# A change to a kernel

A Trainium2 kernel in raw Bass. Each change is traced through the code before it is run; then its result is given, and at the end why.

## The inputs

From the reference program:

~~~python
kernel_name = 'mk_sandwich_d1_jaxref_r8_8b87e7'
~~~

The reference program's inputs, by name, type and shape:

~~~text
L0_attn_hidden_states: float32 [2, 512, 512]
L0_attn_Wq_a: float32 [512, 192]
L0_attn_q_a_ln_w: float32 [192]
L0_attn_Wq_b: float32 [192, 6144]
L0_attn_Wkv_a: float32 [512, 128]
L0_attn_kv_a_ln_w: float32 [64]
L0_attn_Wkv_b: float32 [64, 8192]
L0_attn_Wo: float32 [4096, 512]
L0_ffn_w1q: float32 [1376, 128]
L0_ffn_a1: float32 [2, 512]
L0_ffn_b1: float32 [1376, 2]
L0_ffn_w3q: float32 [1376, 128]
L0_ffn_a3: float32 [2, 512]
L0_ffn_b3: float32 [1376, 2]
L0_ffn_w2q: float32 [512, 344]
L0_ffn_a2: float32 [2, 1376]
L0_ffn_b2: float32 [512, 2]
~~~

## The kernel

This version passes the check below. Parts that the changes do not touch are left out, as marked.

~~~python
import concourse.bass as bass
from concourse import mybir
import numpy as np
F32 = mybir.dt.float32
F32R = mybir.dt.float32r
ALU = mybir.AluOpType
ACT = mybir.ActivationFunctionType
AX = mybir.AxisListType
P = 128
BATCH, SEQ, D = 2, 512, 512
TOK = BATCH * SEQ
TB = TOK // P
QB = SEQ // P
DC = D // P
H, PAIRS = 32, 16
RQ, RKV = 192, 64
NOPE, ROPE, VD = 128, 64, 128
HR = ROPE // 2
LAT = RQ + RKV + ROPE
SCALE = float(NOPE + ROPE) ** -0.5
LN_EPS, RMS_EPS = 1e-5, 1e-6
BIG = 3.0e38
XB = 5
GATE, UP = (5, 6, 0), (7, 2, 1)
YB = (4, 5, 6)
TQ = (XB, 4)
UNITS = 2 * QB
RING = (0, 1, 2, 0, 1, 2, 0, 1, 2, 0, 1, 2, 0, 1, 2, 1)
BACK = [next(d for d in range(1, 17) if RING[k - d] == RING[k]) for k in range(16)]
PU = BATCH * UNITS
HID, RANK = 1376, 2
FOLD = 4
W2C = HID // FOLD
RT = (W2C + P - 1) // P
RROWS = [min(P, W2C - P * r) for r in range(RT)]
SQ_COLS = 2 * 2 * P + 2 * RKV + 2 * 2 * ROPE
SV_COLS = 2 * RKV + 2 * D
LORA_SCALE = 0.5
CST_BYTES = 4 * (3 * SEQ + 8)
# ... lines 40 to 42 left out
    def __init__(self, nc, start, end):
        self.nc, self.at, self.end = nc, start, end
    def take(self, name, shape, dt=F32):
        t = self.nc.alloc_sbuf_tensor_at(name, shape, dt, offset=self.at)
        self.at += (4 * int(np.prod(shape[1:])) + 31) // 32 * 32
        assert self.at <= self.end, (name, self.at, self.end)
        return t
def build(nc, x_d, wa_d, lnw_d, cst_d, kcs_d, sq_d, sv_d, w13_d, bs_d, a13_d, a2_d, w2_d, b2_d, out_d):
    rinv_d = nc.dram_tensor("rinv_scratch", [2, QB, P], F32, kind="Internal").ap()
    wvo_d = nc.dram_tensor("wvo_scratch", [PAIRS, P, D], F32, kind="Internal").ap()
# ... lines 53 to 65 left out
    att = Map(nc, late, top)
# ... lines 67 to 75 left out
    sv = att.take("sv", [P, SV_COLS])
# ... lines 77 to 79 left out
    qrot = att.take("qrot", [P, 2, SEQ])
    qswp = att.take("qswp", [P, 2, SEQ])
    ss = att.take("ss", [P, 3, SEQ])
    pr = att.take("pr", [P, 4, SEQ])
    rsb = att.take("rsb", [P, SEQ])
    vs = att.take("vs", [P, D])
    att.at += 32
    pt = att.take("pt", [P, 2, 2, QB, SEQ])
    r8 = qswp[0:2 * QB, 0, 0:P]
    negmax = small[:, 0:8]
    rsum = small[:, 8:24]
    rinv = small[:, 24:32]
    fir = Map(nc, start + 4 * P + 32 + CST_BYTES, late)
    xa = fir.take("xa", [P, TB, D])
    xn = fir.take("xn", [P, TB, D])
    xt_hi = fir.take("xt_hi", [P, 4, DC, P], F32R)
# ... lines 96 to 148 left out
    bank = [nc.alloc_psum_tensor(f"bank{i}", [P, 512], F32) for i in range(8)]
    def slot(q):
        return (15, 14, 13, 12, 11, 10, 5, 4, 3, 2, 9, 8, 7, 6, 1, 0)[q]
    def absorbed(w):
        return bank[6 if isinstance(w, int) and w == 0 else XB]
    def product(t):
        return t % 2 if t else 6
    def sems(phase, words):
        return Semaphores((n, nc.alloc_semaphore(f"{phase}_{n}")) for n in words.split())
    f = sems("first", """eps_set table_set stats_made_raw ident_zero ident_made wa_in lnw_in cst_in kcs_in stats_made std_made rstd_made xn_made
        x_turned xt_hi_made xt_split wa_hi_made wa_split lat_made squares_summed std_rms_made rstd_rms_made
        q_scaled q_doubled qn_made krot_parts kvn_made qk_turned qk_hi_made qk_split""")
    rope = lambda k: sq[:, SQ_COLS - 4 * ROPE:SQ_COLS].rearrange("p (k h n) -> p k h n", k=2, h=2)[:, k]
    x_in = [nc.alloc_semaphore(f"x_in{t}") for t in range(TB)]
    a = sems("attention", """sq_in sv_in wq_made wq_hi_made wq_split rope_hi_made rope_lo_made rope_split q_made q_rotated pe_added qt_hi_made qt_split
        s_made s_masked exp_made p_turned p_moved o_made rinv_made r_made r_moved r_out r_in o_scaled
        wvo_made wvo_moved wvo_out""")
    c = sems("projection", """xn2_made wv_in0 wv_in1 wv_in2 wv_copied wv_hi_made wv_split o_hi_made o_split o_used x1_in w13_in bs_in a13_in
        dve_step std1_made z_made std2_made fold_made dots_raw dots_made lt_zero y_turned xt2_moved lp_hi_made lp_split""")
    g = sems("forward", """wd_in b2_in a2_in w_hi_made w_split xf_hi_made xf_split bs_hi_made bs_split bs_fixed wd_hi_made wd_split
# ... lines 169 to 174 left out
    with block:
        @block.sync
        def _(sp):
# ... lines 178 to 181 left out
            sp.dma_start(lnw[:, :], lnw_d).then_inc(f.lnw_in, 16)
            sp.dma_start(kcs[:, :, :, :], kcs_d).then_inc(f.kcs_in, 16)
            for t in range(4, TB):
                sp.dma_start(xa[:, t, :], xb[t]).then_inc(x_in[t], 16)
            sp.dma_start(sq[:, :], sq_d[0]).then_inc(a.sq_in, 16)
            sp.dma_start(cst[:, :], cst_d).then_inc(f.cst_in, 16)
            sp.dma_start(sv[:, :], sv_d[0]).then_inc(a.sv_in, 16)
            def send_r(m):
                sp.wait_ge(a.r_moved, m + 1)
                sp.dma_start(rinv_d.rearrange("h i q -> (h i) q"), r8).then_inc(a.r_out, 16)
                sp.wait_ge(a.r_out, 16 * (m + 1))
                for h in range(2):
                    sp.dma_start(rsb[RKV * h:RKV * (h + 1), :].rearrange("p (o n) -> p o n", o=1),
                                 rinv_d[h:h + 1].rearrange("h i q -> h (i q)").unsqueeze(0).to_broadcast([RKV, 1, SEQ]))\
                      .then_inc(a.r_in, 16)
            def load_sq(p):
                sp.wait_ge(a.wq_split, p)
                sp.wait_ge(a.rope_split, p)
                sp.dma_start(sq[:, :], sq_d[p]).then_inc(a.sq_in, 16)
            def load_sv(p):
                sp.wait_ge(a.wvo_made, p)
                sp.dma_start(sv[:, :], sv_d[p]).then_inc(a.sv_in, 16)
            def store_wvo(p):
                sp.wait_ge(a.wvo_moved, p + 1)
                sp.dma_start(wvo_d[p], vs[:, :]).then_inc(a.wvo_out, 16)
            load_sq(1)
            load_sq(2)
            send_r(0)
            load_sv(1)
            store_wvo(0)
            for p in range(1, PAIRS - 2):
                send_r(2 * p - 1)
                load_sq(p + 2)
                send_r(2 * p)
                load_sv(p + 1)
                store_wvo(p)
            send_r(2 * PAIRS - 5)
            send_r(2 * PAIRS - 4)
            load_sv(PAIRS - 1)
            store_wvo(PAIRS - 2)
            send_r(2 * PAIRS - 3)
            sp.wait_ge(a.q_made, 4 * PAIRS)
            for k in range(PAIRS // 2):
                if k == 3:
                    send_r(2 * PAIRS - 2)
                if k == 4:
                    store_wvo(PAIRS - 1)
                if k >= 3:
                    sp.wait_ge(c.wv_split, 2 * (k - 2))
                if k == PAIRS // 2 - 1:
                    send_r(2 * PAIRS - 1)
                    sp.wait_ge(a.wvo_out, 16 * PAIRS)
                sp.dma_start(wv_raw[:, k % 3, :, :], wvo_d[2 * k:2 * k + 2].rearrange("a p n -> p a n"))\
                  .then_inc((c.wv_in0, c.wv_in1, c.wv_in2)[k % 3], 16)
            sp.wait_ge(a.o_scaled, 2 * PAIRS)
            sp.dma_start(x1[:, :, :], xb.rearrange("t p d -> p t d")).then_inc(c.x1_in, 16)
            sp.wait_ge(c.wv_split, PAIRS)
            sp.dma_start(a13[:, :, :], a13_d).then_inc(c.a13_in, 16)
# ... lines 240 to 252 left out
        def _(pool):
# ... lines 254 to 261 left out
            def add_rotated(gi, h):
                pool.wait_ge(a.q_rotated, gi + 1)
                nc.gpsimd.tensor_tensor(qrot[RKV:P, h, :], qrot[RKV:P, h, :], qswp[RKV:P, h, :], ALU.add)\
                  .then_inc(a.pe_added, 1)
            def query_lo(gi, b, h, added):
                pool.wait_ge(a.pe_added, added)
                pool.wait_ge(a.qt_hi_made, gi + 1)
                nc.gpsimd.tensor_tensor(qt_lo[:, b, h, :], qrot[:, h, :], qt_hi[:, b, h, :].bitcast(F32), ALU.subtract)\
                  .then_inc(a.qt_split, 1)
            def rope_lo(w):
                pool.wait_ge(a.rope_hi_made, w + 1)
                nc.gpsimd.tensor_tensor(w1_lo[:, :, RKV:P], rope(0), w1_hi[:, :, RKV:P].bitcast(F32), ALU.subtract)\
                  .then_inc(a.rope_lo_made, 1)
                pool.wait_ge(a.rope_lo_made, w + 1)
                nc.gpsimd.tensor_tensor(w2[64:P, :, RKV:P], rope(1)[64:P], w2[64:P, :, RKV:P].bitcast(F32), ALU.subtract)\
                  .then_inc(a.rope_split, 1)
                pool.wait_ge(a.rope_split, w + 1)
            def body(p, last=False):
                for b in (1,) if last else (1, 0):
                    for h in range(2):
                        gi = 4 * p + (2 if b else 4) + h
                        pool.wait_ge(a.qt_split, gi)
                        add_rotated(gi, h)
                        if b and h == 0 and not last:
                            pool.wait_ge(a.pe_added, gi + 1)
                            rope_lo(p + 1)
                        query_lo(gi, b, h, gi + 1)
# ... lines 289 to 309 left out
            for hf in range(2):
                for r in range(RT):
                    n = RROWS[r]
                    for k in range(1, FOLD):
# ... lines 314 to 317 left out
                        nc.gpsimd.tensor_tensor(fs[0:n, hf, r, :], gu[0:n, at(0), :] if k == 1 else fs[0:n, hf, r, :],
                                                gu[0:n, at(k), :], ALU.add).then_inc(g.fold_added, 1)
        @block.scalar
        def _(act):
            def lat_view(t):
                return bank[2 + t % 2]
            def weights_hi(w, first=False):
                act.wait_ge(a.wq_made, w + 1)
                if not first:
                    act.wait_ge(a.q_made, 4 * w)
                pv = absorbed(w)[:, 0:4 * RKV].rearrange("p (k h n) -> p k h n", k=2, h=2)
                nc.scalar.activation(w1_hi[:, :, RKV:P], rope(0), ACT.Copy)
                nc.scalar.activation(w2[:, :, RKV:P], rope(1), ACT.Copy).then_inc(a.rope_hi_made, 1)
                nc.scalar.activation(w1_hi[:, :, 0:RKV], pv[:, 0], ACT.Copy)
                nc.scalar.activation(w2[:, :, 0:RKV], pv[:, 1], ACT.Copy).then_inc(a.wq_hi_made, 1)
            def query_hi(gi, b, h, s_done=None):
                act.wait_ge(a.pe_added, gi + 1)
                if s_done is not None:
                    act.wait_ge(a.s_made, s_done)
                nc.scalar.activation(qt_hi[:, b, h, :], qrot[:, h, :], ACT.Copy).then_inc(a.qt_hi_made, 1)
            def exponent(U, k, s_first=False, old=None):
                n = P * (k % QB + 1)
                act.wait_ge(a.s_masked, U + 1)
                if not s_first:
                    act.wait_ge(a.p_turned, U - 3)
                if old is not None:
                    act.wait_ge(a.rinv_made, old)
                nc.scalar.activation(pr[:, k % 4, 0:n], ss[:, RING[k], 0:n], ACT.Exp, bias=negmax[:, k % 8:k % 8 + 1],
                                     scale=-1.0, accum_out=rsum[:, k:k + 1]).then_inc(a.exp_made, 1)
            def move_p(U, k, old=None):
                i, h, b = k % QB, k // QB % 2, k // UNITS
                act.wait_ge(a.p_turned, U + 1)
                if old is not None:
                    act.wait_ge(a.o_made, old)
                nc.scalar.activation(pt[:, b, h, 0:i + 1, i * P:(i + 1) * P],
                                     bank[2 + k % 2][:, 0:(i + 1) * P].rearrange("p (j q) -> p j q", q=P),
                                     ACT.Copy).then_inc(a.p_moved, 1)
            def move_r(m, turned=None, first=False):
                act.wait_ge(a.r_made, m + 1)
                if turned is not None:
                    act.wait_ge(a.p_turned, turned)
                if not first:
                    act.wait_ge(a.o_scaled, m)
                nc.scalar.activation(r8, bank[2][0:2 * QB, 3 * P:], ACT.Copy).then_inc(a.r_moved, 1)
            def split_weights(q):
                act.wait_ge((c.wv_in0, c.wv_in1, c.wv_in2)[q // 2 % 3], 16 * (q // 6 + 1))
                nc.scalar.activation(wv[:, slot(q), 0, :], wv_raw[:, q // 2 % 3, q % 2, :], ACT.Copy)\
                  .then_inc(c.wv_hi_made, 1)
            def split_output(t, hh):
                if t:
                    act.wait_ge(c.o_used, 2 * t + hh - 1)
                if hh:
                    act.wait_ge(a.o_scaled, 2 * PAIRS - (1 if t < QB else 0))
                nc.scalar.activation(o_s[:, hh, 0, :, :], ot[:, t, 8 * hh:8 * hh + 8, :], ACT.Copy)\
                  .then_inc(c.o_hi_made, 1)
            def lora_hi(u):
                act.wait_ge(c.y_turned, u + 1)
                nc.scalar.activation(lx[:, u * P:(u + 1) * P], bank[4][:, 0:P], ACT.Copy,
                                     scale=cst[:, 3 * SEQ:3 * SEQ + 1]).then_inc(c.lp_hi_made, 1)
            def second_deviation(u):
                act.wait_ge(c.dve_step, 9 * u + 7)
                nc.scalar.activation(st2[:, 8:9], st2[:, 7:8], ACT.Sqrt, bias=eps_ln).then_inc(c.std2_made, 1)
            def normalise_sum(u):
                act.wait_ge(c.dve_step, 9 * u + 9)
                if u:
                    act.wait_ge(c.dots_made, u)
                nc.scalar.activation(xn2[:, :], x1[:, u, :], ACT.Identity, scale=st2[:, 11:12],
                                     bias=st2[:, 12:13]).then_inc(c.xn2_made, 1)
            def move_turned(u):
                act.wait_ge(c.y_turned, u + 1)
                nc.scalar.activation(xft[:, u * P:(u + 1) * P], bank[4][:, P:2 * P], ACT.Copy).then_inc(c.xt2_moved, 1)
            def body(p, first=False, last=False):
                for k in range(PU):
                    if last and k == 6:
                        split_output(0, 0)
                    if last and k in (13, 14):
                        if k == 13:
                            act.wait_ge(a.o_made, 2 * PAIRS - 1)
                        split_weights(k - 7)
                    if k == 0 and not first:
                        move_r(2 * p - 1, PU * p + 1)
                    if k == UNITS:
                        move_r(2 * p, PU * p + UNITS + 1, first)
                    move_p(PU * p + k, k, 2 * p - 1 + k // UNITS if k % UNITS == 0 and not first else None)
                    n = k + 2
                    if n < PU:
                        exponent(PU * p + n, n, first and n < 4, 2 * p if n == UNITS and not first else None)
                    elif not last:
                        exponent(PU * p + n, n - PU, False, 2 * p + 1 if n == PU else None)
                    if k == (2 if first else 1) and not last:
                        weights_hi(p + 1)
                    if k in ((2, 4) if first else (1, 4)):
                        h = k // 4
                        query_hi(4 * p + 2 + h, 1, h, None if first else PU * (p - 1) + UNITS + QB * (h + 1))
                    if k in (9, 12) and not last:
                        h = k // 12
                        query_hi(4 * p + 4 + h, 0, h, PU * p + QB * (h + 1))
                    if k == 10:
                        act.wait_ge(a.wvo_made, p + 1)
                        if not first:
                            act.wait_ge(a.wvo_out, 16 * p)
                        nc.scalar.activation(vs[:, :], bank[XB][:, :], ACT.Copy).then_inc(a.wvo_moved, 1)
            act.wait_ge(f.eps_set, 1)
            nc.scalar.activation(eps[:, 2:3], eps_ln, ACT.Sqrt).then_inc(f.table_set, 1)
            def deviation(t):
                act.wait_ge(f.stats_made, t + 1)
                nc.scalar.activation(st1[:, t, 8:9], st1[:, t, 7:8], ACT.Sqrt, bias=eps_ln).then_inc(f.std_made, 1)
            deviation(0)
            for t in range(TB + 4):
                if 0 <= t - 3 < TB:
                    u = t - 3
                    act.wait_ge(f.lat_made, u + 1)
                    nc.scalar.activation(sqj[:, 0, :], lat_view(u)[:, 0:RQ], ACT.Square, scale=RQ ** -0.5,
                                         accum_out=st1[:, u, 10:11]).then_inc(f.squares_summed, 1)
                    nc.scalar.activation(sqj[:, 1, 0:RKV], lat_view(u)[:, RQ:RQ + RKV], ACT.Square, scale=RKV ** -0.5,
                                         accum_out=st1[:, u, 11:12]).then_inc(f.squares_summed, 1)
                    act.wait_ge(f.squares_summed, 2 * (u + 1))
                    nc.scalar.activation(st1[:, u, 12:14], st1[:, u, 10:12], ACT.Sqrt, bias=eps_rms)\
                      .then_inc(f.std_rms_made, 1)
                if 0 <= t - 1 < TB:
                    u = t - 1
                    act.wait_ge(f.x_turned, u + 1)
                    if u >= 4:
                        act.wait_ge(f.lat_made, u - 3)
                    nc.scalar.activation(xt_hi[:, u % 4, :, :], bank[u % 2][:, :].rearrange("p (c n) -> p c n", c=DC),
                                         ACT.Copy).then_inc(f.xt_hi_made, 1)
                if 0 <= t - 4 < TB:
                    u = t - 4
# ... lines 446 to 451 left out
                if t == 0:
                    act.wait_ge(f.wa_in, 16)
                    for k in range(DC):
                        nc.scalar.activation(wa_hi[:, k, :], wa[:, k, :], ACT.Copy).then_inc(f.wa_hi_made, 1)
                if t + 1 < TB:
                    deviation(t + 1)
                if t == 4:
                    weights_hi(0, first=True)
                if t in (TB + 1, TB + 3):
                    h = (t - TB - 1) // 2
                    query_hi(h, 0, h)
                if t == TB + 2:
                    exponent(0, 0, True)
            exponent(1, 1, True)
            body(0, first=True)
            for p in range(1, PAIRS - 1):
                body(p)
            body(PAIRS - 1, last=True)
            split_weights(8)
            split_weights(9)
            split_output(0, 1)
# ... lines 473 to 479 left out
            for t in range(TB + 1):
# ... lines 481 to 501 left out
                if t in (3, 4):
                    nc.scalar.activation(w13_hi[:, t - 3, :], w13[:, t - 3, :], ACT.Copy).then_inc(g.w_hi_made, 1)
                if t == 5:
                    act.wait_ge(c.o_split, 10)
                    act.wait_ge(c.bs_in, 16)
                    nc.scalar.activation(bs_s[:, :], bs[:, :], ACT.Copy, scale=cst[:, 3 * SEQ + 5:3 * SEQ + 6]).then_inc(g.bs_hi_made, 1)
                    act.wait_ge(c.xt2_moved, QB)
                    nc.scalar.activation(xf_hi[:, 0:SEQ], xft[:, 0:SEQ], ACT.Copy).then_inc(g.xf_hi_made, 1)
            def down_hi(hf, r):
                n = RROWS[r]
                act.wait_ge(g.fold_added, 3 * (3 * hf + r + 1))
                nc.scalar.activation(fs_hi[0:n, hf, r, :], fs[0:n, hf, r, :], ACT.Copy).then_inc(g.fs_hi_made, 1)
            def lora_down_hi(hf):
                act.wait_ge(g.la_made, RT * (hf + 1))
                nc.scalar.activation(l2[:, hf, :], bank[3][:, :], ACT.Copy, scale=LORA_SCALE).then_inc(g.l2_hi_made, 1)
            for hf in range(2):
                for n in range(12):
# ... lines 519 to 530 left out
                    if G == 9:
                        move_turned(TB - 1)
                        lora_hi(TB - 1)
                        act.wait_ge(c.xt2_moved, TB)
                        nc.scalar.activation(xf_hi[:, SEQ:TOK], xft[:, SEQ:TOK], ACT.Copy).then_inc(g.xf_hi_made, 1)
                    if G == 8:
                        act.wait_ge(g.wd_in, 16)
                        nc.scalar.activation(wd_hi[:, :, :], wd[:, :, :], ACT.Copy).then_inc(g.wd_hi_made, 1)
                    if n in (7, 11):
                        down_hi(hf, n // FOLD - 1)
# ... lines 541 to 544 left out
                    if G == 7:
                        act.wait_ge(g.b2_in, 16)
                        nc.scalar.activation(b2_s[:, :], b2[:, :], ACT.Copy).then_inc(g.b2_hi_made, 1)
            down_hi(1, RT - 1)
            lora_down_hi(1)
# ... lines 550 to 557 left out
        def _(dve):
            def weights_lo(w):
                dve.wait_ge(a.wq_hi_made, w + 1)
                pv = absorbed(w)[:, 0:4 * RKV].rearrange("p (k h n) -> p k h n", k=2, h=2)
                nc.vector.tensor_tensor(w1_lo[:, :, 0:RKV], pv[:, 0], w1_hi[:, :, 0:RKV].bitcast(F32), ALU.subtract)
                nc.vector.tensor_tensor(w2[64:P, :, 0:RKV], pv[64:P, 1], w2[64:P, :, 0:RKV].bitcast(F32), ALU.subtract)\
                  .then_inc(a.wq_split, 1)
            def rotate_swapped(gi, h, first=False):
                dve.wait_ge(a.q_made, gi + 1)
                if not first:
                    dve.wait_ge(a.pe_added, gi - 1)
                G = bank[6 + h]
                nc.vector.tensor_tensor(qswp[64:96, h, :], G[96:128, :], sin1[96:128, :], ALU.mult)
                nc.vector.tensor_tensor(qswp[96:128, h, :], G[64:96, :], sin1[64:96, :], ALU.mult)
            def rotate_own(gi, h, first=False):
                if not first:
                    dve.wait_ge(a.qt_split, gi - 1)
                nc.vector.tensor_tensor(qrot[:, h, :], bank[6 + h][:, :], cos1, ALU.mult).then_inc(a.q_rotated, 1)
            def mask_and_max(U, k, first=False):
                n = P * (k % QB + 1)
                dve.wait_ge(a.s_made, U + 1)
                if BACK[k] == 2 and not first:
                    dve.wait_ge(a.exp_made, U - 1)
                nc.vector.tensor_tensor_reduce(out=ss[:, RING[k], 0:n], in0=bank[k % 2][:, 0:n], in1=mask[:, SEQ - n:SEQ],
                                               scale=-SCALE, scalar=3.4e38, op0=ALU.add, op1=ALU.min,
                                               accum_out=negmax[:, k % 8:k % 8 + 1]).then_inc(a.s_masked, 1)
            def invert(m, b, first=False):
                dve.wait_ge(a.exp_made, UNITS * (m + 1))
                if not first:
                    dve.wait_ge(a.r_made, m)
                nc.vector.reciprocal(rinv, rsum[:, UNITS * b:UNITS * (b + 1)]).then_inc(a.rinv_made, 1)
            def scale_o(m, p, b):
                dve.wait_ge(a.r_in, 32 * (m + 1))
                dve.wait_ge(a.o_made, m + 1)
                nc.vector.tensor_tensor(ot[:, b * QB:(b + 1) * QB, p, :],
                                        bank[4][:, :].rearrange("p (t n) -> p t n", t=QB),
                                        rsb[:, :].rearrange("p (t n) -> p t n", t=QB), ALU.mult).then_inc(a.o_scaled, 1)
            def split_weights(q):
                raw = wv_raw[:, q // 2 % 3, q % 2, :]
                if q < 6:
                    dve.wait_ge((c.wv_in0, c.wv_in1, c.wv_in2)[q // 2], 16)
                    nc.vector.tensor_copy(wv[:, slot(q), 0, :], raw).then_inc(c.wv_copied, 1)
                    dve.wait_ge(c.wv_copied, q + 1)
                else:
                    dve.wait_ge(c.wv_hi_made, q - 5)
                nc.vector.tensor_tensor(wv[:, slot(q), 1, :], raw, wv[:, slot(q), 0, :].bitcast(F32), ALU.subtract)\
                  .then_inc(c.wv_split, 1)
            def split_output(t, hh):
                dve.wait_ge(c.o_hi_made, 2 * t + hh + 1)
                nc.vector.tensor_tensor(o_s[:, hh, 1, :, :], ot[:, t, 8 * hh:8 * hh + 8, :],
                                        o_s[:, hh, 0, :, :].bitcast(F32), ALU.subtract).then_inc(c.o_split, 1)
            def lora_lo(u):
                dve.wait_ge(c.lp_hi_made, u + 1)
                nc.vector.scalar_tensor_tensor(lx[:, u * P:(u + 1) * P], bank[4][:, 0:P], cst[:, 3 * SEQ + 1:3 * SEQ + 2],
                                               lx[:, u * P:(u + 1) * P].bitcast(F32), ALU.mult, ALU.add)\
                  .then_inc(c.lp_split, 1)
            def body(p, first=False, last=False):
                for k in range(PU):
                    n = k + 2
                    if n < PU or not last:
                        mask_and_max(PU * p + n, n % PU)
                    if k == 7:
                        invert(2 * p, 0, first)
                    if k == 15:
                        invert(2 * p + 1, 1)
                    if last and k == 7:
                        split_output(0, 0)
                    if last and k >= 8:
                        split_weights(k - 8)
                    b, r, gi = (1, k, 4 * p + 2) if k < UNITS else (0, k - UNITS, 4 * p + 4)
                    if k < UNITS or not last:
                        if first and k in (1, 2):
                            rotate_swapped(gi + k - 1, k - 1)
                            if k == 1:
                                rotate_own(gi, 0)
                        elif first and k == 3:
                            weights_lo(p + 1)
                            rotate_own(gi + 1, 1)
                        elif r == 1:
                            rotate_swapped(gi + 1, 1)
                        elif r in (0, 2) and not (first and k == 0):
                            rotate_own(gi + r // 2, r // 2)
                        if k == 2 and not first and not last:
                            weights_lo(p + 1)
                        if r == 7 and not last:
                            rotate_swapped(gi + 2, 0)
                    if k == 6 and not first:
                        scale_o(2 * p - 1, p - 1, 1)
                    if k == 13:
                        scale_o(2 * p, p, 0)
            nc.vector.memset(eps_ln, LN_EPS)
            nc.vector.memset(eps_rms, RMS_EPS).then_inc(f.eps_set, 1)
            def moments(t):
                dve.wait_ge(x_in[t], 16)
                nc.vector.bn_stats(st1[:, t, 0:6], xa[:, t, :]).then_inc(f.stats_made_raw, 1)
                dve.wait_ge(f.stats_made_raw, t + 1)
                nc.vector.bn_aggr(st1[:, t, 6:8], st1[:, t, 0:6]).then_inc(f.stats_made, 1)
            def normalise(t):
                dve.wait_ge(f.std_made, t + 1)
                nc.vector.reciprocal(st1[:, t, 9:10], st1[:, t, 8:9]).then_inc(f.rstd_made, 1)
                dve.wait_ge(f.rstd_made, t + 1)
                nc.vector.tensor_scalar(xn[:, t, :], xa[:, t, :], st1[:, t, 6:7], st1[:, t, 9:10],
                                        ALU.subtract, ALU.mult).then_inc(f.xn_made, 1)
            moments(0)
            for t in range(TB + 4):
# ... lines 663 to 667 left out
                if 0 <= t - 3 < TB:
# ... lines 669 to 685 left out
                    nc.vector.scalar_tensor_tensor(kvn[:, u, 0:RKV], lat[:, RQ:RQ + RKV], rc, lnw[:, RQ:RQ + RKV],
                                                   ALU.mult, ALU.mult).then_inc(f.qn_made, 1)
                if t < TB:
                    normalise(t)
# ... lines 690 to 699 left out
                                            ql_hi[:, :, u * P:(u + 1) * P].bitcast(F32), ALU.subtract)
                    nc.vector.tensor_tensor(kt_lo[:, u * P:(u + 1) * P], tq[:, 2 * P:3 * P],
                                            kt_hi[:, u * P:(u + 1) * P].bitcast(F32), ALU.subtract)\
                      .then_inc(f.qk_split, 1)
                if t == TB:
                    dve.wait_ge(f.cst_in, 16)
                if t in (TB, TB + 1):
                    rotate_swapped(t - TB, t - TB, first=True)
                    rotate_own(t - TB, t - TB, first=True)
                if t in (TB + 2, TB + 3):
                    mask_and_max(t - TB - 2, t - TB - 2, first=True)
            body(0, first=True)
            for p in range(1, PAIRS - 1):
                body(p)
            body(PAIRS - 1, last=True)
            split_weights(8)
            split_weights(9)
            split_output(0, 1)
            steps = [0]
            def step(ins, sem):
                steps[0] += 1
                ins.then_inc(sem, 1)
                dve.wait_ge(sem, steps[0])
            def statistics(st, src, sem):
                step(nc.vector.bn_stats(st[:, 0:6], src), sem)
                step(nc.vector.bn_aggr(st[:, 6:8], st[:, 0:6]), sem)
            def second_scale(u):
                dve.wait_ge(c.std2_made, u + 1)
                step(nc.vector.reciprocal(st2[:, 11:12], st2[:, 8:9]), c.dve_step)
                step(nc.vector.tensor_scalar(st2[:, 12:13], st2[:, 6:7], st2[:, 11:12], -1.0, ALU.mult, ALU.mult),
                     c.dve_step)
            def fold_sum(u):
                dve.wait_ge(c.xn2_made, u + 1)
                if u >= 2:
                    dve.wait_ge(c.y_turned, u - 1)
                nc.vector.tensor_reduce(fold[:, u % 2, :], xn2[:, :].rearrange("p (c n) -> p n c", c=DC), AX.X, ALU.add)\
                  .then_inc(c.fold_made, 1)
# ... lines 737 to 753 left out
            def split_gate(n):
                r, k = n // FOLD, n % FOLD
                cols = slice(k * W2C + r * P, k * W2C + r * P + RROWS[r])
                dve.wait_ge(g.w_hi_made, 2)
                nc.vector.tensor_tensor(w13_lo[:, :, cols], w13[:, :, cols], w13_hi[:, :, cols].bitcast(F32),
                                        ALU.subtract).then_inc(g.w_split, 1)
# ... lines 760 to 803 left out
            def down_lo(hf, r):
                n = RROWS[r]
                dve.wait_ge(g.fs_hi_made, 3 * hf + r + 1)
                nc.vector.tensor_tensor(fs_lo[0:n, hf, r, :], fs[0:n, hf, r, :], fs_hi[0:n, hf, r, :].bitcast(F32),
                                        ALU.subtract).then_inc(g.fs_split, 1)
            def lora_down_lo(hf):
                dve.wait_ge(g.l2_hi_made, hf + 1)
                nc.vector.scalar_tensor_tensor(l2[:, hf, :], bank[3][:, :], cst[:, 3 * SEQ + 2:3 * SEQ + 3],
                                               l2[:, hf, :].bitcast(F32), ALU.mult, ALU.subtract).then_inc(g.l2_split, 1)
# ... lines 813 to 880 left out
        def _(pe):
            def three(out, w_hi, w_lo, x_hi, x_lo, start, stop):
                nc.tensor.matmul(out, w_hi, x_hi, start=start, stop=False)
                nc.tensor.matmul(out, w_hi, x_lo, start=False, stop=False)
                return nc.tensor.matmul(out, w_lo, x_hi, start=False, stop=stop)
            def absorb_query(w):
                pe.wait_ge(a.sq_in, 16 * (w + 1))
                for k in range(2):
                    for h in range(2):
                        last = nc.tensor.matmul(absorbed(w)[:, (2 * k + h) * RKV:(2 * k + h + 1) * RKV],
                                                sq[:, (2 * h + k) * P:(2 * h + k + 1) * P],
                                                sq[:, 4 * P + h * RKV:4 * P + (h + 1) * RKV], start=True, stop=True)
                last.then_inc(a.wq_made, 1)
            def query(gi, b, h, w=None, first=False):
                if w is not None:
                    pe.wait_ge(a.wq_split, w + 1)
                    pe.wait_ge(a.rope_split, w + 1)
                if not first:
                    pe.wait_ge(a.q_rotated, gi - 1)
                out, tok = bank[6 + h][:, :], slice(b * SEQ, (b + 1) * SEQ)
                three(out, w1_hi[:, h, :], w1_lo[:, h, :], ql_hi[:, 0, tok], ql_lo[:, 0, tok], True, False)
                nc.tensor.matmul(out, w2[:, h, :], ql_hi[:, 1, tok], start=False, stop=False)
                nc.tensor.matmul(out, w2[:, h, :], ql_lo[:, 1, tok], start=False, stop=True).then_inc(a.q_made, 1)
            def scores(U, k, gi, first=False):
                i, h, b = k % QB, k // QB % 2, k // UNITS
                if i == 0:
                    pe.wait_ge(a.qt_split, gi + 1)
                if not first:
                    pe.wait_ge(a.s_masked, U - 1)
                keys = slice(b * SEQ, b * SEQ + (i + 1) * P)
                three(bank[k % 2][:, 0:(i + 1) * P], qt_hi[:, b, h, i * P:(i + 1) * P], qt_lo[:, b, h, i * P:(i + 1) * P],
                      kt_hi[:, keys], kt_lo[:, keys], True, True).then_inc(a.s_made, 1)
            def turn_p(U, k, first=False, r=None):
                pe.wait_ge(a.exp_made, U + 1)
                if not first:
                    pe.wait_ge(a.p_moved, U - 1)
                if r is not None:
                    turn_r(r)
                for j in range(k % QB + 1):
                    last = nc.tensor.transpose(bank[2 + k % 2][:, j * P:(j + 1) * P], pr[:, k % 4, j * P:(j + 1) * P],
                                               ident[:, :])
                last.then_inc(a.p_turned, 1)
            def output(m, b, js, first=False):
                if 0 in js:
                    pe.wait_ge(a.p_moved, UNITS * (m + 1))
                    if not first:
                        pe.wait_ge(a.o_scaled, m)
                for j in js:
                    for h in range(2):
                        last = nc.tensor.matmul(bank[4][RKV * h:RKV * (h + 1), j * P:SEQ], kvn[:, QB * b + j, 0:RKV],
                                                pt[:, b, h, j, j * P:SEQ], start=(j == 0), stop=(j == QB - 1),
                                                skip_group_check=True)
                if QB - 1 in js:
                    last.then_inc(a.o_made, 1)
            def turn_r(m):
                pe.wait_ge(a.rinv_made, m + 1)
                nc.tensor.transpose(bank[2][0:2 * QB, 3 * P:], rinv, ident[:, :]).then_inc(a.r_made, 1)
            def absorb_output(p):
                pe.wait_ge(a.sv_in, 16 * (p + 1))
                for h in range(2):
                    last = nc.tensor.matmul(bank[XB][RKV * h:RKV * (h + 1), :], sv[:, h * RKV:(h + 1) * RKV],
                                            sv[:, 2 * RKV + h * D:2 * RKV + (h + 1) * D], start=True, stop=True)
                last.then_inc(a.wvo_made, 1)
            def project(t, hh, ks=range(PAIRS // 2)):
                pe.wait_ge(c.o_split, 2 * t + hh + 1)
                if t >= 2 and hh == 0:
                    pe.wait_ge(c.z_made, t - 1)
                for k in ks:
                    q = 8 * hh + k
                    if t == 0:
                        pe.wait_ge(c.wv_split, q + 1)
                    last = three(bank[product(t)][:, :], o_s[:, hh, 0, k, :], o_s[:, hh, 1, k, :],
                                 wv[:, slot(q), 0, :], wv[:, slot(q), 1, :], q == 0, q == PAIRS - 1)
                if PAIRS // 2 - 1 in ks:
                    last.then_inc(c.o_used, 1)
            def body(p, first=False, last=False):
                for k in range(PU):
                    n = k + 2
                    if n < PU:
                        scores(PU * p + n, n, 4 * p + n // QB)
                    elif not last:
                        scores(PU * p + n, n - PU, 4 * p + 4)
                    if k == 0 and not last:
                        if first:
                            pe.wait_ge(f.qk_split, TB - 1)
                        else:
                            pe.wait_ge(a.wvo_moved, p)
                        absorb_query(p + 1)
                    if k == 1 and not first:
                        output(2 * p - 1, 1, [0])
                    if k == 2 and not first:
                        output(2 * p - 1, 1, [1, 2, 3])
                    if k in (5, 7) and not last:
                        query(4 * p + 4 + k // 7, 0, k // 7, p + 1)
                    if k == 9:
                        if last:
                            pe.wait_ge(a.wvo_moved, p)
                        else:
                            pe.wait_ge(a.wq_split, p + 2)
                        absorb_output(p)
                        output(2 * p, 0, [0], first)
                    if k == 10:
                        output(2 * p, 0, [1, 2, 3])
                    if last and k in (11, 12, 13, 14, 15):
                        project(0, 0, {11: (0,), 12: (1,), 13: (2,), 14: (3, 4), 15: (5,)}[k])
                    if k in (13, 15) and not last:
                        query(4 * p + 6 + k // 15, 1, k // 15)
                    turn_p(PU * p + k, k, first and k < 2,
                           2 * p if k == UNITS else 2 * p - 1 if k == 0 and not first else None)
                    if first and k < 2:
                        if k == 0:
                            pe.wait_ge(f.qk_split, TB)
                        query(2 + k, 1, k)
            pe.wait_ge(f.ident_made, 1)
            for t in range(TB + 4):
# ... lines 996 to 1004 left out
                if 0 <= t - 4 < TB:
                    u = t - 4
                    tq = bank[TQ[u % 2]]
                    pe.wait_ge(f.qn_made, u + 1)
                    pe.wait_ge(f.kvn_made, u + 1)
                    pe.wait_ge(f.q_doubled, u + 1)
                    if u >= 2:
                        pe.wait_ge(f.qk_split, u - 1)
                    nc.tensor.transpose(tq[:, 0:P], qn[:, u, 0:P], ident[:, :])
                    nc.tensor.transpose(tq[:, P:2 * P], qn[:, u, P:2 * P], ident[:, :])
                    nc.tensor.transpose(tq[:, 2 * P:3 * P], kvn[:, u, :], ident[:, :]).then_inc(f.qk_turned, 1)
                if t == TB:
                    pe.wait_ge(f.qk_split, QB)
                    for h in range(2):
                        query(h, 0, h, 0 if h == 0 else None, first=True)
                if 0 <= t - 2 < TB:
                    u = t - 2
                    pe.wait_ge(f.xt_split, u + 1)
                    if u >= 2:
                        pe.wait_ge(f.qn_made, u - 1)
                    for k in range(DC):
                        if u == 0:
                            pe.wait_ge(f.wa_split, k + 1)
                        last = three(bank[2 + u % 2][:, 0:LAT], xt_hi[:, u % 4, k, :], xt_lo[:, u % 4, k, :],
                                     wa_hi[:, k, :], wa_lo[:, k, :], k == 0, k == DC - 1)
                    last.then_inc(f.lat_made, 1)
                if t == 4:
                    absorb_query(0)
                if t in (TB + 2, TB + 3):
                    scores(t - TB - 2, t - TB - 2, 0, first=True)
            body(0, first=True)
            for p in range(1, PAIRS - 1):
                body(p)
            body(PAIRS - 1, last=True)
            output(2 * PAIRS - 1, 1, [0, 1, 2, 3])
            def turn_y(u):
                pe.wait_ge(c.fold_made, u + 1)
                pe.wait_ge(c.dots_made, u + 1)
                if u:
                    pe.wait_ge(c.xt2_moved, u)
                    pe.wait_ge(c.lp_split, u)
                nc.tensor.transpose(bank[4][:, P:2 * P], fold[:, u % 2, :], ident[:, :])
                nc.tensor.transpose(bank[4][:, 0:P], lt[:, u % 2, :, :].rearrange("p g n -> p (g n)"), ident[:, :]).then_inc(c.y_turned, 1)
            turn_r(2 * PAIRS - 1)
            pe.wait_ge(a.s_masked, PU * PAIRS)
# ... lines 1050 to 1057 left out
            def hidden(which, G):
                n, tok = G % 12, slice(G // 12 * SEQ, (G // 12 + 1) * SEQ)
                j = n % FOLD * W2C + n // FOLD * P
                return bank[(GATE, UP)[which][G % 3]][0:RROWS[n // FOLD], :], slice(j, j + RROWS[n // FOLD]), tok
            def gate_or_up(which, G):
                out, cols, tok = hidden(which, G)
                three(out, w13_hi[:, which, cols], w13_lo[:, which, cols], xf_hi[:, tok], xf_lo[:, tok], True, False)
            def low_rank(G):
                for j in range(4):
                    out, cols, tok = hidden(j % 2, G + j // 2)
                    nc.tensor.matmul(out, bs_s[32 * j:32 * j + 32, cols], lx[32 * j:32 * j + 32, tok], start=False, stop=True,
                                     tile_position=(32 * j, 0)).then_inc((g.gate_made, g.up_made)[j % 2], 1)
            def lora_down(hf, r):
                G, rows = 12 * hf + 4 * r, RROWS[r]
                pe.wait_ge(g.a2_in, 16)
                pe.wait_ge(g.gu_made, G + 4)
                if hf and r == 0:
                    pe.wait_ge(g.l2_split, 1)
                for k in range(FOLD):
                    last = nc.tensor.matmul(bank[3][32 * k:32 * k + 32, :], a2[0:rows, r, k, :], gu[0:rows, (G + k) % 8, :],
                                            start=(r == 0), stop=(r == RT - 1), tile_position=(0, 32 * k),
                                            skip_group_check=True)
                last.then_inc(g.la_made, 1)
            pe.wait_ge(g.xf_split, 1)
            pe.wait_ge(g.bs_split, 1)
            pe.wait_ge(c.lp_split, QB)
            for hf in range(2):
                for n in range(12):
                    G = 12 * hf + n
# ... lines 1087 to 1127 left out
def kernel(**inputs):
    import concourse.bacc as bacc
    from concourse.bass_utils import run_bass_kernel_spmd
    I = {k.removeprefix("L0_"): np.asarray(v) for k, v in inputs.items()}
# ... lines 1132 to 1134 left out
    def put(shape, *parts):
        a = np.zeros(shape, f32)
        for at, v in parts:
            a[at] = v
        return a
# ... lines 1140 to 1171 left out
    sv = np.concatenate([vT.reshape(PAIRS, P, -1), wo.reshape(PAIRS, P, -1)], 2)
# ... lines 1173 to 1186 left out
    args = [nc.dram_tensor(k, v.shape, F32, kind="ExternalInput").ap() for k, v in arrays.items()]
    out = nc.dram_tensor("out", x.shape, F32, kind="ExternalOutput").ap()
# ... lines 1189 to 1192 left out
~~~

## The check

Each version is built for the chip and then run in the instruction-level simulator with its race detector on. The run must end, and the outputs must be finite and agree with the reference within bounds. A version can fail by a data race, a semaphore race, a deadlock, NaN or inf, wrong values, a read of memory that it has not written, or a refusal by the build. The simulator fills memory that was never written with NaN and refuses most reads of bytes that still belong to an earlier tile.

## Change 1, to the kernel above

~~~diff
--- before.py
+++ after.py
@@ -28,6 +28,8 @@
 RING = (0, 1, 2, 0, 1, 2, 0, 1, 2, 0, 1, 2, 0, 1, 2, 1)
 BACK = [next(d for d in range(1, 17) if RING[k - d] == RING[k]) for k in range(16)]
 PU = BATCH * UNITS
+EARLY = {4: ((0, 7, 0),), 5: ((1, 7, 1),), 6: ((2, 7, 2),), 7: ((3, 7, 3), (4, 6, 0)), 10: ((5, 2, 0),)}
+NE = 6
 HID, RANK = 1376, 2
 FOLD = 4
 W2C = HID // FOLD
@@ -86,6 +88,8 @@
     att.at += 32
     pt = att.take("pt", [P, 2, 2, QB, SEQ])
     r8 = qswp[0:2 * QB, 0, 0:P]
+    sve = Map(nc, att.at - 4 * 4 * QB * SEQ, att.at).take("sve", [P, NE, SV_COLS])
+    early = [pr[:, j, :] for j in range(4)] + [ss[:, 2, :], vs[:, :]]
     negmax = small[:, 0:8]
     rsum = small[:, 8:24]
     rinv = small[:, 24:32]
@@ -159,6 +163,7 @@
         x_turned xt_hi_made xt_split wa_hi_made wa_split lat_made squares_summed std_rms_made rstd_rms_made
         q_scaled q_doubled qn_made krot_parts kvn_made qk_turned qk_hi_made qk_split""")
     rope = lambda k: sq[:, SQ_COLS - 4 * ROPE:SQ_COLS].rearrange("p (k h n) -> p k h n", k=2, h=2)[:, k]
+    sve_in = [nc.alloc_semaphore(f"sve_in{j}") for j in range(NE)]
     x_in = [nc.alloc_semaphore(f"x_in{t}") for t in range(TB)]
     a = sems("attention", """sq_in sv_in wq_made wq_hi_made wq_split rope_hi_made rope_lo_made rope_split q_made q_rotated pe_added qt_hi_made qt_split
         s_made s_masked exp_made p_turned p_moved o_made rinv_made r_made r_moved r_out r_in o_scaled
@@ -185,7 +190,9 @@
                 sp.dma_start(xa[:, t, :], xb[t]).then_inc(x_in[t], 16)
             sp.dma_start(sq[:, :], sq_d[0]).then_inc(a.sq_in, 16)
             sp.dma_start(cst[:, :], cst_d).then_inc(f.cst_in, 16)
-            sp.dma_start(sv[:, :], sv_d[0]).then_inc(a.sv_in, 16)
+            for j in range(NE):
+                sp.dma_start(sve[:, j, :], sv_d[j]).then_inc(sve_in[j], 16)
+            sp.dma_start(sv[:, :], sv_d[NE]).then_inc(a.sv_in, 16)
             def send_r(m):
                 sp.wait_ge(a.r_moved, m + 1)
                 sp.dma_start(rinv_d.rearrange("h i q -> (h i) q"), r8).then_inc(a.r_out, 16)
@@ -204,28 +211,26 @@
             def store_wvo(p):
                 sp.wait_ge(a.wvo_moved, p + 1)
                 sp.dma_start(wvo_d[p], vs[:, :]).then_inc(a.wvo_out, 16)
-            load_sq(1)
-            load_sq(2)
-            send_r(0)
-            load_sv(1)
-            store_wvo(0)
-            for p in range(1, PAIRS - 2):
-                send_r(2 * p - 1)
-                load_sq(p + 2)
+            for j in range(NE):
+                if j == 2:
+                    load_sq(1)
+                sp.wait_ge(a.wvo_moved, j + 1)
+                sp.dma_start(wvo_d[j], early[j]).then_inc(a.wvo_out, 16)
+            for p in range(PAIRS - 1):
+                if p:
+                    send_r(2 * p - 1)
+                if p + 2 < PAIRS:
+                    load_sq(p + 2)
                 send_r(2 * p)
-                load_sv(p + 1)
-                store_wvo(p)
-            send_r(2 * PAIRS - 5)
-            send_r(2 * PAIRS - 4)
-            load_sv(PAIRS - 1)
-            store_wvo(PAIRS - 2)
+                if p + NE + 1 < PAIRS:
+                    load_sv(p + NE + 1)
+                if p + NE < PAIRS:
+                    store_wvo(p + NE)
             send_r(2 * PAIRS - 3)
             sp.wait_ge(a.q_made, 4 * PAIRS)
             for k in range(PAIRS // 2):
                 if k == 3:
                     send_r(2 * PAIRS - 2)
-                if k == 4:
-                    store_wvo(PAIRS - 1)
                 if k >= 3:
                     sp.wait_ge(c.wv_split, 2 * (k - 2))
                 if k == PAIRS // 2 - 1:
@@ -412,16 +417,19 @@
                     if k in (9, 12) and not last:
                         h = k // 12
                         query_hi(4 * p + 4 + h, 0, h, PU * p + QB * (h + 1))
-                    if k == 10:
-                        act.wait_ge(a.wvo_made, p + 1)
-                        if not first:
-                            act.wait_ge(a.wvo_out, 16 * p)
+                    if k == 10 and p + NE < PAIRS:
+                        act.wait_ge(a.wvo_made, p + NE + 1)
+                        act.wait_ge(a.wvo_out, 16 * (p + NE))
                         nc.scalar.activation(vs[:, :], bank[XB][:, :], ACT.Copy).then_inc(a.wvo_moved, 1)
             act.wait_ge(f.eps_set, 1)
             nc.scalar.activation(eps[:, 2:3], eps_ln, ACT.Sqrt).then_inc(f.table_set, 1)
             def deviation(t):
                 act.wait_ge(f.stats_made, t + 1)
                 nc.scalar.activation(st1[:, t, 8:9], st1[:, t, 7:8], ACT.Sqrt, bias=eps_ln).then_inc(f.std_made, 1)
+            def move_early(t):
+                for j, b, _ in EARLY[t]:
+                    act.wait_ge(a.wvo_made, j + 1)
+                    nc.scalar.activation(early[j], bank[b][:, :], ACT.Copy).then_inc(a.wvo_moved, 1)
             deviation(0)
             for t in range(TB + 4):
                 if 0 <= t - 3 < TB:
@@ -434,6 +442,8 @@
                     act.wait_ge(f.squares_summed, 2 * (u + 1))
                     nc.scalar.activation(st1[:, u, 12:14], st1[:, u, 10:12], ACT.Sqrt, bias=eps_rms)\
                       .then_inc(f.std_rms_made, 1)
+                if 4 <= t - 1 < TB:
+                    move_early(t - 1)
                 if 0 <= t - 1 < TB:
                     u = t - 1
                     act.wait_ge(f.x_turned, u + 1)
@@ -457,12 +467,15 @@
                     deviation(t + 1)
                 if t == 4:
                     weights_hi(0, first=True)
-                if t in (TB + 1, TB + 3):
-                    h = (t - TB - 1) // 2
-                    query_hi(h, 0, h)
+                if t == TB + 1:
+                    query_hi(0, 0, 0)
                 if t == TB + 2:
+                    act.wait_ge(a.wvo_out, 16)
                     exponent(0, 0, True)
+            move_early(TB + 2)
+            act.wait_ge(a.wvo_out, 16 * (NE - 2))
             exponent(1, 1, True)
+            query_hi(1, 0, 1)
             body(0, first=True)
             for p in range(1, PAIRS - 1):
                 body(p)
@@ -703,11 +716,13 @@
                       .then_inc(f.qk_split, 1)
                 if t == TB:
                     dve.wait_ge(f.cst_in, 16)
-                if t in (TB, TB + 1):
-                    rotate_swapped(t - TB, t - TB, first=True)
-                    rotate_own(t - TB, t - TB, first=True)
                 if t in (TB + 2, TB + 3):
                     mask_and_max(t - TB - 2, t - TB - 2, first=True)
+                if t in (TB, TB + 2):
+                    h = (t - TB) // 2
+                    rotate_swapped(h, h, first=True)
+                    rotate_own(h, h, first=True)
+            dve.wait_ge(a.wvo_out, 16 * (NE - 1))
             body(0, first=True)
             for p in range(1, PAIRS - 1):
                 body(p)
@@ -935,12 +950,21 @@
             def turn_r(m):
                 pe.wait_ge(a.rinv_made, m + 1)
                 nc.tensor.transpose(bank[2][0:2 * QB, 3 * P:], rinv, ident[:, :]).then_inc(a.r_made, 1)
-            def absorb_output(p):
-                pe.wait_ge(a.sv_in, 16 * (p + 1))
+            def absorb_output(j, b=XB, w=sv):
+                pe.wait_ge(a.sv_in if j >= NE else sve_in[j], 16 * (j - NE + 1) if j >= NE else 16)
                 for h in range(2):
-                    last = nc.tensor.matmul(bank[XB][RKV * h:RKV * (h + 1), :], sv[:, h * RKV:(h + 1) * RKV],
-                                            sv[:, 2 * RKV + h * D:2 * RKV + (h + 1) * D], start=True, stop=True)
+                    last = nc.tensor.matmul(bank[b][RKV * h:RKV * (h + 1), :], w[:, h * RKV:(h + 1) * RKV],
+                                            w[:, 2 * RKV + h * D:2 * RKV + (h + 1) * D], start=True, stop=True)
                 last.then_inc(a.wvo_made, 1)
+            def absorb_early(t):
+                for j, b, moved in EARLY[t]:
+                    if moved:
+                        pe.wait_ge(a.wvo_moved, moved)
+                    if b == 6:
+                        pe.wait_ge(a.wq_split, 1)
+                    if b == 2:
+                        pe.wait_ge(f.qn_made, TB - 1)
+                    absorb_output(j, b, sve[:, j, :])
             def project(t, hh, ks=range(PAIRS // 2)):
                 pe.wait_ge(c.o_split, 2 * t + hh + 1)
                 if t >= 2 and hh == 0:
@@ -964,7 +988,7 @@
                         if first:
                             pe.wait_ge(f.qk_split, TB - 1)
                         else:
-                            pe.wait_ge(a.wvo_moved, p)
+                            pe.wait_ge(a.wvo_moved, min(p + NE, PAIRS))
                         absorb_query(p + 1)
                     if k == 1 and not first:
                         output(2 * p - 1, 1, [0])
@@ -972,12 +996,10 @@
                         output(2 * p - 1, 1, [1, 2, 3])
                     if k in (5, 7) and not last:
                         query(4 * p + 4 + k // 7, 0, k // 7, p + 1)
+                    if k == 9 and p + NE < PAIRS:
+                        pe.wait_ge(a.wq_split, p + 2)
+                        absorb_output(p + NE)
                     if k == 9:
-                        if last:
-                            pe.wait_ge(a.wvo_moved, p)
-                        else:
-                            pe.wait_ge(a.wq_split, p + 2)
-                        absorb_output(p)
                         output(2 * p, 0, [0], first)
                     if k == 10:
                         output(2 * p, 0, [1, 2, 3])
@@ -1015,6 +1037,7 @@
                     nc.tensor.transpose(tq[:, 2 * P:3 * P], kvn[:, u, :], ident[:, :]).then_inc(f.qk_turned, 1)
                 if t == TB:
                     pe.wait_ge(f.qk_split, QB)
+                    pe.wait_ge(a.wvo_moved, NE - 1)
                     for h in range(2):
                         query(h, 0, h, 0 if h == 0 else None, first=True)
                 if 0 <= t - 2 < TB:
@@ -1030,8 +1053,13 @@
                     last.then_inc(f.lat_made, 1)
                 if t == 4:
                     absorb_query(0)
+                if 4 <= t < TB:
+                    absorb_early(t)
                 if t in (TB + 2, TB + 3):
                     scores(t - TB - 2, t - TB - 2, 0, first=True)
+                if t == TB + 2:
+                    absorb_early(t)
+            pe.wait_ge(a.wvo_moved, NE)
             body(0, first=True)
             for p in range(1, PAIRS - 1):
                 body(p)
~~~

### Trace

1. Hunks in order.
- Constants: EARLY gives (pair, bank, wvo_moved count) per loop step; NE = 6.
- SBUF: `sve` [P,6,1152] laid over the end of `pt`; `early` = pr 0..3, ss row 2, vs.
- Semaphores: six `sve_in`.
- SP prologue: six loads into sve, and sv now takes pair 6.
- SP stores: pairs 0..5 from `early`; the main loop is rewritten with an offset of NE; the k == 4 store is gone.
- ACT: the k == 10 move is shifted by NE; `move_early`; waits on wvo_out of 16 and 64; query_hi(1) moves later.
- DVE: rotation of head 1 moves to TB+2; a wait on wvo_out of 80.
- PE: absorb_output takes a bank and a weight; absorb_early; waits on wvo_moved.

2. Does sve fit, and who else uses those bytes? pt takes 2*2*4*512*4 = 32768 bytes; `4 * 4 * QB * SEQ` is also 32768, so sve starts where pt does. It needs 6*1152*4 = 27648 bytes. The first pt write is move_p(0), on ACT behind p_turned 1. PE reaches that transpose only after `pe.wait_ge(a.wvo_moved, NE)`, which needs wvo_made 6, hence all reads of sve. Closed by that wait. Further overlays in lines 96 to 148 are left out.

3. Are sve's loads identified before they are read? Each has its own semaphore, and absorb_output(j) waits `sve_in[j]` at 16. For j = 6 it waits sv_in at 16, and for j = 15 at 160. load_sv(p + 7) runs for p = 0..8, which with the prologue makes ten loads and 160. It waits wvo_made p + 7, i.e. pair p + 6 has been consumed. This agrees.

4. Banks. Bank 7 takes pairs 0,1,2,3 at t = 4..7. Pair 1 waits wvo_moved 1, pair 2 waits 2, pair 3 waits 3. Bank 6 for pair 4 held absorbed(0); `pe.wait_ge(a.wq_split, 1)` follows its DVE readers, and those wait on wq_hi_made from ACT. At TB, wvo_moved >= 5 precedes query into banks 6 and 7. Bank 2 at TB+2 last held lat 6, and qn_made >= 7 is the same kind of guard as the loop's own `f.qn_made, u - 1`. turn_p(0) into bank 2 follows wvo_moved 6. No collision appears.

5. Deadlock? PE at t = 7 issues lat for u = 5, then pairs 3 and 4. ACT at t = 8 waits lat_made 6, then moves 3 and 4, giving wvo_moved 5; PE at t = 8 can pass. PE at t = 10 does scores(0), then pair 5; ACT finishes exponent(0) and moves pair 5. query_hi(1) waits pe_added 2, fed by DVE's rotation at t = 10, which waits only q_made 2. PE's scores(1) has i = 1 and needs no second qt_split; scores(4) in body k = 2 does, after query_hi(1). SP at j = 2 waits wq_split 1, from the t = 4 weights; at p = 0 load_sq(2) comes before send_r(0), as before. The initial pool lines are left out. No cycle appears in the printed lines.

6. Later trips. Body p = 0, k = 9 computes pair 6 and k = 10 moves it behind wvo_out 96. p = 9 does pair 15 behind wvo_out 240. For p >= 10 none remain. SP's store_wvo(p + 6) covers 6..15, total 16 stores. send_r runs 0; 1,2; ... 27,28; then 29: complete. load_sq(p + 2) reaches 15. PE's min(p + 6, 16) agrees with the moves made. The counts close.

7. Now the buffers in `early` while the stores read them. SP does:
`sp.wait_ge(a.wvo_moved, j + 1)` and then `sp.dma_start(wvo_d[j], early[j]).then_inc(a.wvo_out, 16)`. Nothing waits on wvo_out between trips. With wvo_moved at 2, store 1 is issued while store 0 may still be running. Store 2 waits load_sq(1)'s conditions and wvo_moved 3; neither mentions wvo_out. By t = 10 on ACT, moves 0..4 have all been issued, so up to five stores can be in flight on one semaphore.

8. Who relies on a partial count? ACT:
`act.wait_ge(a.wvo_out, 16)` before exponent(0), which writes pr[:,0], the source of store 0. Does 16 mean store 0 is done? Each store increments through up to 16 engines that finish independently. The Trainium skill's DMA page states that when two DMAs in flight share a semaphore, a wait for an earlier multiple of 16 can pass before that DMA has landed, because the later one's completions fill the count. It also says completion is not FIFO per issuing engine. So stores 0 and 1 (or 2, 3, 4) can together meet 16 with store 0 still reading pr[:,0].

9. Could another order close it? PE and ACT never wait on wvo_out earlier; wvo_moved only says ACT wrote the source. Store order on SP is issue order. So no line closes it.

10. The next waits are of the same kind. `16 * (NE - 2)` = 64 before exponent(1), which writes pr[:,1], is meant for stores 0..3, but store 4 and perhaps 5 are outstanding. DVE's 80 before mask_and_max writes ss row 2 needs stores 0..4 while 5 may be running. ACT's 96 at k = 10 is the full total and is sound. Before the change only one vs store was open at a time, since ACT waited `16 * p` before refilling vs; that serial order is what went away. The loads beside it use separate semaphores (x_in, sve_in, wv_in0..2); the stores do not.

11. Is it a data race first or a semaphore race? The direct defect is that a wait for 16 can be met by different stores' increments. The overwrite of pr[:,0] follows from it. The semaphore fault is met at the wait itself, before exponent writes anything, and rests on the program's order rather than on one timing.

12. Weighing: space, banks, counts and deadlock close. The shared wvo_out, with several stores in flight and partial thresholds of 16, 64 and 80, does not. The forecast is a semaphore race at the ACT wait for 16; the residual doubt is whether the checker credits same-queue stores with in-order completion.

Verdict before the run: it fails with a semaphore race (chance of passing: 17 in 100).

### Result

The version failed with a semaphore race.

~~~text
SemaphoreRace: Activation (I-1153) waits for semaphore $171 attention_wvo_out >= 16, which can be met by SP (I-148) (incremented it to 16) and also by SP (I-159) (incremented it to 80): on hardware the wait may pass after either.
~~~

## Trying a fix

Steps 7 and 8 found it: ACT's wait I-1153 for `wvo_out >= 16` counts on store 0 (I-148), yet I-159, which brings the count to 80, is unordered with both. Ordering the stores on SP mends 16, 64 and step 10's 80 together.

~~~diff
--- before.py
+++ after.py
@@ -216,4 +216,6 @@
                     load_sq(1)
                 sp.wait_ge(a.wvo_moved, j + 1)
+                if j:
+                    sp.wait_ge(a.wvo_out, 16 * j)
                 sp.dma_start(wvo_d[j], early[j]).then_inc(a.wvo_out, 16)
             for p in range(PAIRS - 1):
~~~

Store j now starts only after stores 0 to j - 1 have landed, so increments beyond 16, 64 or 80 are ordered after those counted. Totals stay 96 and 256. The new SP waits depend only on stores already issued, so they add no cycle, and no semaphore or space is added. The risk left is a second fault in the early banks or in overlays on left-out lines. Chance of passing: 85 in 100.

The patched version passed the check.

The pass confirms that ordering the early stores on SP removes the fault at 16 and leaves none at 64 or 80 for the check to find; the patched version was not run on a chip. It cures the fault, and keeps the early pairs and their buffers. It gives up the overlap between the six early stores. One semaphore per early store, with the waits moved to those, would have kept it.

## Why change 1 failed

The rule comes from the Trainium skill's DMA page: a DMA's engines finish independently, so with two DMAs in flight on one semaphore, the later one's increments can fill the count meant for the earlier. An increment that a wait does not count is safe when it is ordered after the increments counted, or after the wait. Before the change, ACT's `act.wait_ge(a.wvo_out, 16 * p)` before refilling `vs` kept one store open at a time.

A chip could be harmed: `exponent(0)` may overwrite `pr[:, 0, 0:128]` while store 0 still reads it, corrupting `wvo_d[0]` (not run).

The trace in hindsight. The forecast was right, and step 8 decided it. Two steps are false. Step 1 lays `sve` over the end of `pt`; it starts where `pt` starts, as step 2 says, and leaves the last 32768 - 27648 = 5120 bytes of `pt` uncovered. Step 6 ends the sends with "then 29: complete"; `send_r(2 * PAIRS - 2)` and `send_r(2 * PAIRS - 1)` follow in the `wv_raw` loop, so the last is 31. Neither touches the fault.

Step 10 named the same weakness at 64 and 80; the patched version keeps both waits, and SP's new waits make them sound. The result settles step 12's doubt about same-queue credit: the checker does not take issue order on SP for completion order. Step 2's other overlays and step 5's initial pool lines rested on left-out code; the patched version's pass settles them for the simulator only.

To carry over. When a change lets several DMA stores be in flight on one semaphore, check each wait for less than the full total of increments issued by then: if it guards reuse of one store's source buffer, that store needs its own semaphore, or the wait must take the full total, or the increments it does not count must be ordered after those counted (as by serialising the stores) or after the wait.
